# A change to a kernel

A Trainium2 kernel in raw Bass. Each change is traced through the code before it is run; then its result is given, and at the end why.

## The reference

~~~python
import numpy as np
import jax
import jax.numpy as jnp
def _softmax(x, axis=-1):
    return jax.nn.softmax(x, axis=axis)
def _gelu(x):
    return jax.nn.gelu(x, approximate=True)
def _silu(x):
    return jax.nn.silu(x)
def _sigmoid(x):
    return jax.nn.sigmoid(x)
def _layernorm(x, axis=-1, eps=1e-05):
    m = jnp.mean(x, axis=axis, keepdims=True)
    v = jnp.var(x, axis=axis, keepdims=True)
    return (x - m) / jnp.sqrt(v + eps)
def _scatter_add(tgt, idx, src, axis=0):
    return tgt.at[idx].add(src)
def _segment_sum(src, seg, n):
    return jax.ops.segment_sum(src, seg, n)
kernel_name = 'mk_gnn_preln_d1_gnn_r8_6da32f'
def setup_inputs(seed: int=0):
    np.random.seed(seed)
    _w = jnp.asarray
    def _rec_inputs():
        import jax
        import jax.numpy as jnp
        _gk = jax.random.key(seed)
        x = -0.0003713 + 1 * jax.random.normal(jax.random.fold_in(_gk, 1), (6250, 256), jnp.float32)
        _s = jax.random.randint(jax.random.fold_in(_gk, 2), (50000,), 0, 6250, jnp.int32)
        _d = jax.random.randint(jax.random.fold_in(_gk, 3), (50000,), 0, 6250, jnp.int32)
        _loop = jnp.arange(6250, dtype=jnp.int32)
        src = jnp.concatenate([_s, _d, _loop])
        dst = jnp.concatenate([_d, _s, _loop])
        _o = jnp.argsort(dst, stable=True)
        src = src[_o]
        dst = dst[_o]
        edge_attr_2 = -0.000414295 + 0.999828 * jax.random.normal(jax.random.fold_in(_gk, 12), (106250, 2), jnp.float32)
        node_vec1 = jax.random.uniform(jax.random.fold_in(_gk, 13), (6250, 1), jnp.float32, 0.0, 0.999957)
        return (x, src, dst, edge_attr_2, node_vec1)
    x, src, dst, edge_attr_2, node_vec1 = _rec_inputs()
    def _L0_gnn_setup():
        import jax, jax.numpy as jnp
        import numpy as np
        N_NODES = 6250
        N_EDGES = 100000
        D = 256
        EPS = 1e-08
        BN_EPS = 1e-05
        key = jax.random.key(seed)
        ks = jax.random.split(key, 11)
        return {'h': jax.random.normal(ks[0], (N_NODES, D), jnp.float32), 'eig': jax.random.normal(ks[1], (N_EDGES, 2), jnp.float32), 'snorm_n': jax.random.uniform(ks[2], (N_NODES, 1), jnp.float32), 'W1': jax.random.normal(ks[3], (2 * D, D), jnp.float32) * (1.0 / np.sqrt(2 * D)), 'b1': jnp.zeros((D,), jnp.float32), 'W2': jax.random.normal(ks[4], (4 * D, D), jnp.float32) * (1.0 / np.sqrt(4 * D)), 'b2': jnp.zeros((D,), jnp.float32), 'gamma': jnp.ones((D,), jnp.float32), 'beta': jnp.zeros((D,), jnp.float32), 'src': jax.random.randint(ks[5], (N_EDGES,), 0, N_NODES, jnp.int64 if jax.config.jax_enable_x64 else jnp.int32), 'dst': jax.random.randint(ks[6], (N_EDGES,), 0, N_NODES, jnp.int64 if jax.config.jax_enable_x64 else jnp.int32)}
    _L0_gnn_all = _L0_gnn_setup()
    _L0_gnn_in = {k: v for k, v in _L0_gnn_all.items() if k in ('W1', 'b1', 'W2', 'b2', 'gamma', 'beta')}
    del _L0_gnn_all
    return {'x': x, 'src': src, 'dst': dst, 'edge_attr_2': edge_attr_2, 'node_vec1': node_vec1, 'L0_gnn_W1': _L0_gnn_in['W1'], 'L0_gnn_b1': _L0_gnn_in['b1'], 'L0_gnn_W2': _L0_gnn_in['W2'], 'L0_gnn_b2': _L0_gnn_in['b2'], 'L0_gnn_gamma': _L0_gnn_in['gamma'], 'L0_gnn_beta': _L0_gnn_in['beta']}
def reference(x, src, dst, edge_attr_2, node_vec1, L0_gnn_W1, L0_gnn_b1, L0_gnn_W2, L0_gnn_b2, L0_gnn_gamma, L0_gnn_beta):
    import jax
    import jax.numpy as jnp
    def _L0_gnn_ref(h, eig, snorm_n, W1, b1, W2, b2, gamma, beta, src, dst):
        import jax, jax.numpy as jnp
        import numpy as np
        N_NODES = 6250
        N_EDGES = 100000
        D = 256
        EPS = 1e-08
        BN_EPS = 1e-05
        n = h.shape[0]
        seg = lambda x: jax.ops.segment_sum(x, dst, num_segments=n)
        z2 = jnp.concatenate([h[src], h[dst]], axis=1)
        e = z2 @ W1 + b1
        deg = seg(jnp.ones((dst.shape[0],), h.dtype))
        mean_agg = seg(e) / jnp.maximum(deg, 1.0)[:, None]
        w = eig[:, 0]
        s = seg(jnp.abs(w)) + EPS
        wn = w / s[dst]
        dir_av = seg(e * jnp.abs(wn)[:, None])
        dir_dx = jnp.abs(seg(e * wn[:, None]) - h)
        hc = jnp.concatenate([h, mean_agg, dir_av, dir_dx], axis=1)
        out = hc @ W2 + b2
        out = out * snorm_n
        mu = out.mean(axis=0)
        var = jnp.mean((out - mu) ** 2, axis=0)
        out = (out - mu) / jnp.sqrt(var + BN_EPS) * gamma + beta
        out = jax.nn.relu(out)
        out = h + out
        return out
    h = jnp.maximum(_layernorm(x, axis=-1), 0.0)
    x = x + _L0_gnn_ref(h, edge_attr_2, node_vec1, L0_gnn_W1, L0_gnn_b1, L0_gnn_W2, L0_gnn_b2, L0_gnn_gamma, L0_gnn_beta, src, dst)
    return x
_drawn_inputs = setup_inputs
def setup_inputs(seed=0):
    import zlib
    import numpy as np
    out = dict(_drawn_inputs(seed))
    spreads = {'L0_gnn_b1': (0.0, 0.292),
     'L0_gnn_b2': (0.0, 0.1),
     'L0_gnn_gamma': (1.0, 0.2),
     'L0_gnn_beta': (0.0, 0.1)}
    factors = {}
    for name, (base, spread) in spreads.items():
        noise = np.random.default_rng([zlib.crc32(name.encode()), seed]).standard_normal(out[name].shape)
        drawn = base * np.exp(spread * noise) if base else spread * noise
        out[name] = jnp.asarray(drawn.astype(out[name].dtype))
    for name, factor in factors.items():
        out[name] = (out[name] * factor).astype(out[name].dtype)
    return out
~~~

## The kernel

This version passes the check below. Parts that the changes do not touch are left out, as marked.

~~~python
# ... lines 1 to 3 stand in the diff
F32 = mybir.dt.float32
I32 = mybir.dt.int32
U32 = mybir.dt.uint32
ALU = mybir.AluOpType
ACT = mybir.ActivationFunctionType
AX_X = mybir.AxisListType.X
P = 128
# ... lines 11 to 19 stand in the diff
SRC, DST, REL, ONE = 0, 1, 2, 3
SUPER = 4
SEL = SUMS * WINDOW
NORM_EPS = 1e-5
SUM_EPS = 1e-8
def build(nc, x, src, dst, eig, snorm, W1, b1, W2, b2, gamma, beta, out):
    N = x.shape[0]
    E = src.shape[0]
    tiles = -(-E // P)
    groups = -(-tiles // TILES)
    slots = groups * TILES
    units, rest = divmod(groups, GROUPS)
    margin = -(-N // units)
    NB = 2 * margin
    unit_pairs = units // 2
    PARTS = 2 * GROUPS
    last_nb = N - (unit_pairs * NB - margin)
    full, tail_rows = divmod(N, P)
    supers = full // SUPER
    pairs = supers // 2
# ... lines 40 to 51 stand in the diff
    rec_dram = nc.dram_tensor("edge_records", [P, slots, WORDS], F32).ap()
    ctx = ExitStack()
    with ctx:
        def sb(name, shape, dt=F32):
            return ctx.enter_context(nc.sbuf_tensor(name, shape, dt))
        def sem(name):
            return ctx.enter_context(nc.semaphore(name))
        def sems(name, n):
            return [sem(f"{name}{k}") for k in range(n)]
# ... lines 61 to 74 stand in the diff
        b2_t = small[:, 59:61]
        gamma_t = small[:, 61:63]
        beta_t = small[:, 63:65]
# ... lines 78 to 84 stand in the diff
        inv_rows = spread_b[0:2, 0, :]
        ones = h_blk[:, 0, 0:P]
# ... lines 87 to 93 stand in the diff
        x_sb = [lnb[:, k] for k in (0, 1)]
# ... lines 95 to 101 stand in the diff
        raw_i = [raw[:, k * raw_n:(k + 1) * raw_n].bitcast(I32).rearrange("p (r e) -> p r e", r=rows_in) for k in (0, 1)]
# ... lines 103 to 111 stand in the diff
        scratch = plane[5][:, D:D + 4 * SUPER * D].rearrange("p (k m) -> p k m", k=4)
        fin_h = [scratch[:, k].rearrange("p (c n) -> p c n", c=SUPER) for k in (0, 1)]
# ... lines 114 to 116 left out
        def blocks_before_x(s):
            return -(-(s % 4 * STRIDE + SUPER * D + margin) // NB)
# ... lines 119 to 127 stand in the diff
            return spare[0:rows, bass.ds(first, n * D)].rearrange("p (c n) -> p c n", c=n)
        mv = [small[:, 8 * u:8 * u + 8].rearrange("p (c k) -> p c k", k=2) for u in (0, 1)]
# ... lines 130 to 132 left out
        count = small[:, 40:42]
        vote = small[:, 42:43]
        ok = small[:, 43:44]
# ... lines 136 to 143 left out
        gen_rows = ring[:, 0, 0:D]
        gen_sel = ring[:, 1:3, :].rearrange("p a n -> p (a n)")[:, 0:SUMS * P].rearrange("p (v n) -> p v n", v=SUMS)
# ... lines 146 to 154 stand in the diff
        deg_bc = bank[3][:, 0:NB]
        abs_bc = bank[3][:, NB:2 * NB]
# ... lines 157 to 159 left out
        out_ps = bank[5][:, 0:HALVES * NB].rearrange("p (h n) -> p h n", h=HALVES)
# ... lines 161 to 168 left out
        consts = sem("consts")
        grp_consts = sem("grp_consts")
        by_sum_set = sem("by_sum_set")
# ... lines 172 to 211 left out
        grp_kept = sem("grp_kept")
        grp_ready = sem("grp_ready")
        grp_turned = sem("grp_turned")
        added = sem("added")
# ... lines 216 to 228 left out
        blk_done = sem("blk_done")
# ... lines 230 to 251 left out
        def staggered(engine, first, second, after_first=None, after_second=None):
# ... lines 253 to 274 left out
        def edge_loop(engine, unit, part, before_last=None):
            def pair(k, first_block=False):
                for parity in (0, 1):
                    work = None
                    if not known(k, 0):
                        def work(q, parity=parity):
                            if first_block:
                                part(parity * GROUPS + q, 0, 0, margin)
                            else:
                                part(parity * GROUPS + q, k - 1, (k - 1) * NB - margin, NB)
                    unit(2 * k + parity, parity, k, GROUPS, work)
            pair(0)
            pair(1, first_block=True)
            pair(2)
            with engine.Fori(3, unit_pairs - 1) as k:
                pair(k)
            pair(unit_pairs - 1)
            last_pair_done = 0
            tail = [(a, GROUPS) for a in range(2 * unit_pairs, units)] + [(units, rest)] * bool(rest)
            for a, n in tail:
                def work(q, parity=a % 2):
                    part(parity * GROUPS + q, unit_pairs - 1, (unit_pairs - 1) * NB - margin, NB)
                unit(a, a % 2, unit_pairs, n, work)
                last_pair_done += n
            for p in range(last_pair_done, PARTS):
                part(p, unit_pairs - 1, (unit_pairs - 1) * NB - margin, NB)
            if before_last:
                before_last()
            for p in range(PARTS):
                part(p, unit_pairs, unit_pairs * NB - margin, last_nb)
        def known(number, *values):
            return isinstance(number, int) and number in values
# ... lines 307 to 311 left out
        paired = unit_pairs * PARTS
        block = ctx.enter_context(nc.Block())
        @block.sync
        def _(sp):
# ... lines 316 to 360 left out
            def load_block(p, j, start, w):
                if p == 0:
                    if not known(j, 0):
                        sp.wait_ge(diff_ready, j)
                        sp.wait_ge(h_used, j)
                    sp.dma_start(h_blk[:, :, 0:w], h_t_dram[:, :, bass.ds(start, w)].rearrange("h p n -> p h n")
                                 ).then_inc(blk_loaded, 16)
            def load_again(s):
                k, u = divmod(s, 2)
                n, rows = (SUPER, P) if s < supers else (1, tail_rows)
                sp.dma_start(fin_x(k, u, n, rows), super_rows(x, k, u, n, rows)).then_inc(fx_loaded, 16)
            def load_part(p, j, start, w):
                load_block(p, j, start, w)
# ... lines 374 to 385 stand in the diff
            if not x_early:
                load_rest()
            def store(k, u, n, rows):
                sp.wait_ge(fin_ready[u], k + 1)
                carry_waits(sp)
                sp.dma_start(super_rows(out, k, u, n, rows), fin_x(k, u, n, rows)).then_inc(out_stored[u], 16)
            all_supers(sp, store)
            sp.wait_ge(out_stored[0], 16 * (pairs + 1))
            sp.wait_ge(out_stored[1], 16 * pairs)
        @block.gpsimd
        def _(pool):
            pool.memset(raw_i[0][:, full_rb, :], 0).then_inc(edges_cleared, 1)
            pool.memset(raw_i[1][:, full_rb, :], -1).then_inc(edges_cleared, 1)
            pool.memset(eig_sb[:, full_rb, :], 0.0).then_inc(edges_cleared, 1)
# ... lines 400 to 420 stand in the diff
                        pool.memset(table[:, v, h, :], 0.0).then_inc(planes_zeroed, 1)
            def store_a(k, u, n, rows):
# ... lines 423 to 425 left out
            def store_recs():
                pool.wait_ge(recs_ready, 1)
                pool.dma_start(rec_dram, recs).then_inc(recs_stored, 16)
            def zero(p):
                pool.wait_ge(recs_ready, 1)
                pool.memset(plane[p], 0.0).then_inc(edge_planes_zeroed, 1)
# ... lines 432 to 477 left out
            def residual(k, u, n, rows):
                pool.wait_ge(fin_h_ready[u], k + 1)
                to = fin_x(k, u, n, rows)
                pool.tensor_tensor(to, to, fin_h[u][0:rows, 0:n, :], ALU.add).then_inc(xh_ready[u], 1)
            staggered(pool, scale_again, residual)
        @block.tensor
        def _(pe):
            pe.wait_ge(consts, 5)
            def turn_edges():
                fill = 0
                for a in range(3):
                    pe.wait_ge(edges_float, a + 1)
                    for first in range(0, rows_in, 4):
                        if fill >= 4:
                            pe.wait_ge(edges_copied, fill - 3)
                        for r in range(first, min(first + 4, rows_in)):
                            rows = min(P, slots - r * P)
                            last = pe.transpose(bank[fill % 4][:, (r - first) * P:(r - first) * P + rows],
                                                raw_f[a][0:rows, r, :], ident[0:rows, 0:rows])
# ... lines 497 to 503 stand in the diff
                pe.matmul(bank[1][:, 0:1], ones[:, :], vote, start=True, stop=True).then_inc(vote_sum, 1)
            def turn(k, u, n, rows):
                for p in range(2 if n > 1 else 1):
# ... lines 507 to 513 left out
                    last.then_inc(h_turned[u][p], 1)
# ... lines 515 to 529 left out
            with pe.If(fast(pe) == 0):
# ... lines 531 to 540 left out
                pe.wait_ge(gen_added, slots * rounds + 1)
            pe.nop()
# ... lines 543 to 562 stand in the diff
                nodes = bass.ds(start, w)
                if p == 0:
# ... lines 565 to 575 stand in the diff
                    if not known(j, 0):
                        pe.wait_ge(diff_ready, j)
                        pe.wait_ge(sn_ready, j)
                    for v, to in enumerate((deg_bc, abs_bc, w_bc)):
                        pe.matmul(to[:, 0:w], pick(v, SUMS), sums[0:SUMS, nodes], start=True, stop=True,
                                  skip_group_check=True)
                    for v, to in enumerate((inv_deg, sn_inv_bc[:, 1, :])):
                        pe.matmul(to[:, 0:w], pick(v, 2), inv_rows[:, 0:w], start=True, stop=True,
                                  skip_group_check=True)
# ... lines 585 to 606 stand in the diff
                    if q:
# ... lines 608 to 611 left out
                        turn_group(a, q)
# ... lines 613 to 620 stand in the diff
                for c in range(n):
                    for h in range(HALVES):
                        m = c * P if n > 1 else 0
                        last = pe.transpose(bank[2 * u + c // 2][0:rows, (c % 2) * D + h * P:(c % 2) * D + (h + 1) * P],
                                            fin_y[u][:, h, m:m + rows], ident[:, :])
                last.then_inc(y_turned[u], 1)
            all_supers(pe, turn_back)
        @block.scalar
        def _(act):
            act.dma_start(w1a, W1[0:D, :].rearrange("(k p) n -> p k n", p=P)).then_inc(w1a_loaded, 16)
# ... lines 631 to 679 left out
            act.wait_ge(consts, 5)
# ... lines 681 to 685 left out
            act.activation(sums[0:SUMS, EARLY:NP], table[0:SUMS, 0, 0, EARLY:NP], ACT.Copy).then_inc(sums_zeroed, 1)
# ... lines 687 to 689 left out
            def normal_again(k, u, n, rows):
# ... lines 691 to 694 left out
                for c in range(n):
# ... lines 696 to 703 stand in the diff
                    if s == 0:
# ... lines 705 to 714 left out
            def block_part(p, j, start, w):
                if p == 1:
# ... lines 717 to 719 left out
                    for h in range(HALVES):
                        last = act.activation(b_rows[:, h, 0:w], b_ps[:, h, 0:w], ACT.Identity, bias=b1_t[:, h:h + 1])
                    last.then_inc(b_ready, 1)
                if p == 2:
                    if not known(j, 0):
# ... lines 725 to 748 stand in the diff
                act.activation(bn_std, bn_mv[:, :, 1], ACT.Sqrt, bias=eps[:, :]).then_inc(bn_root, 1)
                act.wait_ge(bn_ready, 1)
            def activate(k, u, n, rows):
# ... lines 752 to 754 left out
                for h in range(HALVES):
                    last = act.activation(fin_y[u][:, h, 0:w], table[:, 0, h, m], ACT.Relu, bias=bn_shift[:, h:h + 1],
                                          scale=bn_scale[:, h:h + 1])
                last.then_inc(y_ready[u], 1)
# ... lines 759 to 768 left out
        def _(dve):
            chained = [0]
            def link(ins):
                chained[0] += 1
                ins.then_inc(prep, 1)
# ... lines 774 to 788 stand in the diff
                                              op0=ALU.is_le, op1=ALU.mult))
# ... lines 790 to 810 stand in the diff
                s = 2 * k + u
                dve.wait_ge(x_loaded[u], 16 * (k + 1))
                for c in range(n):
                    last = dve.bn_stats(stats6[0:rows, c, :], x_sb[u][0:rows, c, :])
                last.then_inc(ln_steps, 1)
# ... lines 816 to 819 left out
                last.then_inc(var_ready, 1)
# ... lines 821 to 826 left out
                m = bass.ds(s * SUPER, n) if n > 1 else slice(full, full + 1)
# ... lines 828 to 838 stand in the diff
            dve.wait_ge(prep, 1)
# ... lines 840 to 872 left out
            dve.memset(sums[0:SUMS, 0:EARLY], 0.0).then_inc(sums_zeroed, 1)
            dve.wait_ge(sums_zeroed, 2)
            dve.wait_ge(planes_zeroed, 3)
            dve.wait_ge(edge_planes_zeroed, 3)
# ... lines 877 to 885 stand in the diff
                    with dve.Fori(0, rounds) as r:
# ... lines 887 to 894 left out
                        dve.tensor_single_scalar(gen_nodes, gen_nodes, float(P), ALU.add).then_inc(gen_steps, 1)
                        dve.wait_ge(gen_summed, n + 1)
                        nodes = bass.ds(r * P, P)
# ... lines 898 to 901 left out
                                          ).then_inc(gen_added, 1)
# ... lines 903 to 932 stand in the diff
                dve.wait_ge(blk_steps, j * STEPS + n)
            def value(v, spread, inverse, j, n, nodes, w):
# ... lines 935 to 938 left out
                return dve.tensor_tensor(to, to, inverse[:, 0:w].unsqueeze(1).to_broadcast([P, HALVES, w]), ALU.mult)
# ... lines 940 to 959 stand in the diff
                if p == PARTS:
                    dve.wait_ge(out_done, j + 1)
                    for h in range(HALVES):
                        last = dve.scalar_tensor_tensor(out=table[:, 0, h, nodes], in0=out_ps[:, h, 0:w],
                                                        scalar=b2_t[:, h:h + 1], in1=sn[:, 0:w], op0=ALU.add, op1=ALU.mult)
                    step(j, STEPS, last)
                    for h in range(HALVES):
# ... lines 967 to 973 stand in the diff
                        part(PARTS, j - 1, start - NB, NB)
                part(p, j, start, w)
            def unit(a, parity, pair, n, work):
                final = known(a, (units if rest else units - 1))
# ... lines 978 to 984 stand in the diff
                        add_late(a, parity, q)
                    if work:
# ... lines 987 to 995 stand in the diff
            edge_loop(dve, unit, part_and_finish)
            part(PARTS, unit_pairs, unit_pairs * NB - margin, last_nb)
            chain = [1]
            def bn_link(ins):
                chain[0] += 1
                ins.then_inc(bn_steps, 1)
                dve.wait_ge(bn_steps, chain[0])
            dve.wait_ge(blk_done, unit_pairs + 1)
            for h in range(HALVES):
                last = dve.bn_aggr(bn_mv[:, h, :], bn[:, h, :, :].rearrange("p a k -> p (a k)"))
            last.then_inc(bn_var, 1)
# ... lines 1007 to 1010 left out
            dve.tensor_tensor(bn_shift, beta_t[:, :], bn_shift, ALU.subtract).then_inc(bn_ready, 1)
# ... lines 1012 to 1022 left out
def kernel(**inputs):
# ... lines 1024 to 1028 left out
    for name in _INS:
        a = np.ascontiguousarray(inputs[name])
        arrays[f"in_{name}"] = a
        args.append(nc.dram_tensor(f"in_{name}", a.shape, mybir.dt.from_np(a.dtype), kind="ExternalInput").ap())
# ... lines 1033 to 1037 left out
~~~

## The check

Each version is built for the chip and then run in the instruction-level simulator with its race detector on. The run must end, and the outputs must be finite and agree with the reference within bounds. A version can fail by a data race, a semaphore race, a deadlock, NaN or inf, wrong values, a read of memory that it has not written, or a refusal by the build. The simulator fills memory that was never written with NaN and refuses most reads of bytes that still belong to an earlier tile. The race detector takes semaphore waits and drains, with what follows from them, as order. Queue order serves between TensorE's matmuls and transposes, except in the row-tile case below; on another engine it does not order a compute instruction's write after an earlier compute instruction's read, whatever the distance. It also counts as data races, when nothing orders them, two engines on one PSUM bank and 32-partition quadrant, reads included; two matmuls from different row tiles of one tiling mode into one bank and quadrant; and two Pool instructions in which different Q7 cores both read or both write the same 16 partitions, the cores being counted from each operand's start partition. A wait on an engine's compute instruction covers its earlier compute instructions. Most reads of SBUF or PSUM bytes last written under another tensor's name are refused, padding included.

## Change 1, to the kernel above

~~~diff
--- before.py
+++ after.py
@@ -1,3 +1,4 @@
+import itertools
 from contextlib import ExitStack
 import concourse.bass as bass
 from concourse import mybir
@@ -11,9 +12,13 @@
 D = 256
 HALVES = D // P
 SUMS = 3
-TILES = 3
-WINDOW = 32
-GROUPS = 4
+RUNS = 2
+RUN_TILES = 2
+TILES = RUNS * RUN_TILES
+WINDOW = 21
+COLS = 64
+IOTA = 32
+GROUPS = 3
 RING = GROUPS
 UNIT = GROUPS * TILES
 WORDS = 6
@@ -40,12 +45,13 @@
     rounds = -(-N // P)
     tile_steps = 1 + 2 * rounds
     EARLY = 2048
+    all_runs = groups * RUNS
     NP = -(-max(N + WINDOW, rounds * P, 6 * SUPER * D) // 4) * 4
     rows_in = -(-slots // P)
     full_rb, rest_rows = divmod(E // P, P)
     tail_edges = E % P
     assert full % (2 * SUPER) == 0 and pairs > 3 and 0 < tail_rows and unit_pairs > 4 and 0 < last_nb <= NB
-    assert rows_in == full_rb + 1 and groups <= 512 and HALVES * NB <= 512 and slots * WORDS <= NP
+    assert rows_in == full_rb + 1 and all_runs <= 512 and HALVES * NB <= 512 and slots * WORDS <= NP
     h_t_dram = nc.dram_tensor("h_t", [HALVES, P, (full + 1) * P], F32).ap()
     a_dram = nc.dram_tensor("a_rows", [N, D], F32).ap()
     xh_dram = nc.dram_tensor("x_plus_h", [N, D], F32).ap()
@@ -61,14 +67,14 @@
         table = sb("table", [P, SUMS, HALVES, NP])
         sums = sb("sums", [P, NP])
         ring = sb("ring", [P, RING * TILES, D + 1])
-        grp = sb("grp", [SEL, D + 1])
-        grp_sums = sb("grp_sums", [SEL, SUMS])
-        by_sum = sb("by_sum", [SEL, SUMS])
-        by_node = sb("by_node", [SEL, WINDOW])
+        grp = sb("grp", [P, D + 1])
+        grp_sums = sb("grp_sums", [P, SUMS])
+        by_sum = sb("by_sum", [P, SUMS])
+        by_node = sb("by_node", [P, RUNS * WINDOW])
         w1b = sb("w1b", [P, HALVES, D])
         w2 = sb("w2", [P, 4 * HALVES, D])
         ident = sb("ident", [P, P])
-        nodes_iota = sb("nodes_iota", [P, WINDOW])
+        nodes_iota = sb("nodes_iota", [P, IOTA])
         small = sb("small", [P, 68])
         eps = small[:, 56:57]
         b1_t = small[:, 57:59]
@@ -78,7 +84,7 @@
         flag = small[:, 65:66].bitcast(I32)
         abs_eps = small[0:2, 66:67]
         rec = sb("rec", [P, 2, UNIT, WORDS])
-        sel = sb("sel", [P, 2, TILES, SUMS, WINDOW])
+        sel = sb("sel", [P, 2, TILES, COLS])
         b_rows = sb("b_rows", [P, HALVES, NB])
         h_blk = sb("h_blk", [P, HALVES, NB])
         spread_b = sb("spread_b", [P, HALVES, NB])
@@ -87,7 +93,7 @@
         sn_inv = sb("sn_inv", [P, 2, NB])
         sn, inv_abs = sn_inv[:, 0, :], sn_inv[:, 1, :]
         bn = sb("bn", [P, HALVES, unit_pairs + 1, 6])
-        bases = sb("bases", [1, units + 1, GROUPS], I32)
+        bases = sb("bases", [1, units + 1, GROUPS * RUNS], I32)
         ln_scale = sb("ln_scale", [P, full + 1])
         ln_shift = sb("ln_shift", [P, full + 1])
         lnb = sums[:, 0:6 * SUPER * D].rearrange("p (k c n) -> p k c n", k=6, c=SUPER)
@@ -95,7 +101,7 @@
         h_sb = [lnb[:, k] for k in (2, 3)]
         ht_sb = [lnb[:, k].rearrange("p c n -> p (c n)").rearrange("p (h n) -> p h n", h=HALVES) for k in (4, 5)]
         a_sb = [ring[:, SUPER * k:SUPER * k + SUPER, 0:D] for k in (0, 1)]
-        w1a = sel[:, :, :, :, :].rearrange("p a t v n -> p (a t v n)")[:, 0:HALVES * D].rearrange("p (h n) -> p h n", h=HALVES)
+        w1a = sel[:, :, :, :].rearrange("p a t c -> p (a t c)")[:, 0:HALVES * D].rearrange("p (h n) -> p h n", h=HALVES)
         plane = [table[:, v, h, :] for v in range(SUMS) for h in range(HALVES)]
         raw = plane[3]
         raw_n = rows_in * P
@@ -103,9 +109,9 @@
         raw_f = [raw[:, k * raw_n:(k + 1) * raw_n].rearrange("p (r e) -> p r e", r=rows_in) for k in (2, 3, 4)]
         mask = [plane[4][:, k * slots:(k + 1) * slots] for k in range(3)]
         eig_sb = plane[4][:, 3 * slots:3 * slots + 2 * raw_n].rearrange("p (r e) -> p r e", r=rows_in)
-        thr_i = plane[4][:, 3 * slots + 2 * raw_n:3 * slots + 2 * raw_n + groups].bitcast(I32)
-        iota_i = plane[4][:, 3 * slots + 2 * raw_n + groups:3 * slots + 2 * raw_n + groups + WINDOW].bitcast(I32)
-        assert 3 * slots + 2 * raw_n + groups + WINDOW <= NP and 5 * raw_n <= NP
+        thr_i = plane[4][:, 3 * slots + 2 * raw_n:3 * slots + 2 * raw_n + all_runs].bitcast(I32)
+        iota_i = plane[4][:, 3 * slots + 2 * raw_n + all_runs:3 * slots + 2 * raw_n + all_runs + IOTA].bitcast(I32)
+        assert 3 * slots + 2 * raw_n + all_runs + IOTA <= NP and 5 * raw_n <= NP
         recs = plane[5][:, 0:slots * WORDS].rearrange("p (t k) -> p t k", k=WORDS)
         STRIDE = NP // 4
         spare = table[:, 1:SUMS, :, :].rearrange("p v h n -> p (v h n)")
@@ -119,9 +125,9 @@
         x_at = {}
         for s in sorted(range(supers + 1), key=blocks_before_x):
             needs = blocks_before_x(s)
-            first = 0 if needs <= unit_pairs - 3 else 6 if needs <= unit_pairs - 2 else PARTS + 2
-            g = max([first] + [g + 1 for g in x_at])
-            x_at[g + (g == PARTS + 3)] = s
+            first = 0 if needs <= unit_pairs - 3 else PARTS if needs <= unit_pairs - 2 else PARTS + 2
+            g = max([first] + [g + (len(x_at[g]) == 2) for g in x_at])
+            x_at.setdefault(g, []).append(s)
         assert STRIDE >= SUPER * D and supers == 12 or supers < 12
         def fin_x(k, u, n, rows):
             first = (2 * k + u) * STRIDE
@@ -146,9 +152,9 @@
         gen_nodes = ring[:, 3, 0:P]
         gen_rec = rec[:, 0, 0, :]
         bank = [ctx.enter_context(nc.psum_tensor(f"bank{k}", [P, 512], F32)) for k in range(8)]
-        group_ps = [bank[k][0:SEL, 0:D + 1] for k in (0, 1)]
-        turned_ps = bank[7][:, 0:HALVES * SEL]
-        turned_sums = bank[7][0:SUMS, HALVES * SEL:HALVES * SEL + WINDOW]
+        group_ps = [bank[k][:, 0:D + 1] for k in (0, 1)]
+        turned_ps = bank[7][:, 0:HALVES * P]
+        turned_sums = bank[7][0:SUMS, HALVES * P:HALVES * P + RUNS * WINDOW]
         def pick(v, rows):
             return ident[0:rows, v:v + 1].to_broadcast([rows, P])
         b_ps = bank[2][:, 0:HALVES * NB].rearrange("p (h n) -> p h n", h=HALVES)
@@ -374,12 +380,12 @@
                 if x_early and known(j, unit_pairs - 2, unit_pairs - 1):
                     g = (j - (unit_pairs - 2)) * PARTS + p
                     if g in x_at and g < groups - paired + PARTS:
-                        s = x_at.pop(g)
                         sp.wait_ge(passed, paired - PARTS + g + 1)
-                        sp.wait_ge(blk_done, blocks_before_x(s))
-                        load_again(s)
+                        for s in x_at.pop(g):
+                            sp.wait_ge(blk_done, blocks_before_x(s))
+                            load_again(s)
             def load_rest():
-                for s in x_at.values():
+                for s in itertools.chain(*x_at.values()):
                     sp.wait_ge(blk_done, unit_pairs - 1 if x_early else unit_pairs + 1)
                     load_again(s)
             edge_loop(sp, unit, load_part, load_rest if x_early else None)
@@ -400,21 +406,16 @@
             pool.memset(ident[:, :], 0.0).then_inc(consts, 1)
             pool.memset(ones[:, :], 1.0).then_inc(consts, 1)
             pool.memset(eps[:, :], NORM_EPS).then_inc(consts, 1)
-            pool.iota(iota_i[:, 0:WINDOW], [[1, WINDOW]], base=0, channel_multiplier=0).then_inc(consts, 1)
-            pool.iota(thr_i[:, 0:paired], [[NB, unit_pairs], [0, PARTS]], base=-margin,
+            pool.iota(iota_i[:, 0:IOTA], [[1, IOTA]], base=0, channel_multiplier=0).then_inc(consts, 1)
+            pool.iota(thr_i[:, 0:RUNS * paired], [[NB, unit_pairs], [0, RUNS * PARTS]], base=-margin,
                       channel_multiplier=0).then_inc(thresholds, 1)
             if groups > paired:
-                pool.iota(thr_i[:, paired:groups], [[0, groups - paired]], base=unit_pairs * NB - margin,
+                pool.iota(thr_i[:, RUNS * paired:all_runs], [[0, all_runs - RUNS * paired]], base=unit_pairs * NB - margin,
                           channel_multiplier=0).then_inc(thresholds, 1)
             pool.wait_ge(consts, 4)
             pool.affine_select(out=ident[:, :], in_=ident[:, :], compare_op=ALU.not_equal, fill=1.0, base=0,
                                pattern=[[-1, P]], channel_multiplier=1).then_inc(consts, 1)
             pool.memset(ring[:, :, D], 1.0).then_inc(grp_consts, 1)
-            pool.memset(by_node[:, :], 0.0).then_inc(grp_consts, 1)
-            for v in range(SUMS):
-                pool.wait_ge(grp_consts, 2 + v)
-                pool.affine_select(out=by_node[:, :], in_=by_node[:, :], compare_op=ALU.not_equal, fill=1.0,
-                                   base=-v * WINDOW, pattern=[[-1, WINDOW]], channel_multiplier=1).then_inc(grp_consts, 1)
             for v in range(SUMS):
                 for h in range(HALVES):
                     if v * HALVES + h < 3:
@@ -497,7 +498,7 @@
                         last.then_inc(edges_turned, 1)
                         fill += 1
                 pe.wait_ge(edges_copied, fill)
-                pe.matmul(bank[0][:, 0:groups], ones[0:1, :], recs[0:1, 0:slots:TILES, DST], start=True, stop=True
+                pe.matmul(bank[0][:, 0:all_runs], ones[0:1, :], recs[0:1, 0:slots:RUN_TILES, DST], start=True, stop=True
                           ).then_inc(base_spread, 1)
             def vote_matmul():
                 pe.wait_ge(voted, 1)
@@ -543,20 +544,24 @@
             pe.sem_inc(passed, RING)
             def sum_group(a, parity, q):
                 g = a * GROUPS + q
+                g_parity = (parity + q) % 2
                 if not known(g, 0, 1):
                     pe.wait_ge(grp_kept, g - 1)
                 pe.wait_ge(sel_ready, g + 1)
                 pe.wait_ge(gathered[q], 16 * TILES * (a + 1))
-                for t in range(TILES):
-                    last = pe.matmul(group_ps[q % 2], sel[:, q % 2, t, :, :].rearrange("p v n -> p (v n)"),
-                                     ring[:, q * TILES + t, :], start=(t == 0), stop=(t == TILES - 1))
+                for i in range(RUN_TILES):
+                    for u in range(RUNS):
+                        t = u * RUN_TILES + i
+                        last = pe.matmul(group_ps[g_parity][u * COLS:(u + 1) * COLS, :], sel[:, g_parity, t, :],
+                                         ring[:, q * TILES + t, :], start=(i == 0), stop=(i == RUN_TILES - 1),
+                                         tile_position=(0, u * COLS), skip_group_check=True)
                 last.then_inc(passed, 1)
             def turn_group(a, q):
                 g = a * GROUPS + q
                 pe.wait_ge(grp_ready, g + 1)
-                pe.wait_ge(added, g + 1)
+                pe.wait_ge(added, RUNS * g + 1)
                 for h in range(HALVES):
-                    pe.transpose(turned_ps[:, h * SEL:(h + 1) * SEL], grp[:, h * P:(h + 1) * P], ident[0:SEL, 0:SEL])
+                    pe.transpose(turned_ps[:, h * P:(h + 1) * P], grp[:, h * P:(h + 1) * P], ident[:, :])
                 pe.matmul(turned_sums, grp_sums[:, :], by_node[:, :], start=True, stop=True,
                           skip_group_check=True).then_inc(grp_turned, 1)
             def product(p, j, start, w):
@@ -565,11 +570,10 @@
                     pe.wait_ge(blk_loaded, 16 * j + 16)
                     if not known(j, 0):
                         pe.wait_ge(b_ready, j)
-                if p < 2:
-                    for h in range(HALVES):
-                        last = pe.matmul(b_ps[:, p, 0:w], w1b[:, h, p * P:(p + 1) * P], h_blk[:, h, 0:w],
-                                         start=(h == 0), stop=(h == HALVES - 1), skip_group_check=True)
-                if p == 1:
+                    for ho in range(HALVES):
+                        for h in range(HALVES):
+                            last = pe.matmul(b_ps[:, ho, 0:w], w1b[:, h, ho * P:(ho + 1) * P], h_blk[:, h, 0:w],
+                                             start=(h == 0), stop=(h == HALVES - 1), skip_group_check=True)
                     last.then_inc(b_done, 1)
                 if p == 2:
                     pe.wait_ge(rows_ready, j + 1)
@@ -585,22 +589,31 @@
                     pe.matmul(sn_inv_bc[:, 0, 0:w], pick(SUMS, SUMS + 1), sums[0:SUMS + 1, nodes], start=True, stop=True,
                               skip_group_check=True).then_inc(bc_ready, 1)
                 inputs = [h_blk[:, :, 0:w]] + [table[:, v, :, nodes] for v in range(SUMS)]
-                for i in range(*{2: (0, 2), 3: (2, 4), 4: (4, 7), 5: (7, 10), 6: (10, 13), 7: (13, 16)}.get(p, (0, 0))):
-                    c, h, ho = i // 4, i // 2 % 2, i % 2
-                    if i == 0 and not known(j, 0):
+                for c in {2: [0], 3: [1], 4: [2], PARTS: [3]}.get(p, []):
+                    if c == 0 and not known(j, 0):
                         pe.wait_ge(blk_done, j)
-                    if i == 4:
+                    if c == 1:
                         pe.wait_ge(val_ready, 2 * j + 1)
-                    if i == 8:
+                    if c == 2:
                         pe.wait_ge(val_ready, 2 * j + 2)
-                    if i == 12:
+                    if c == 3:
                         pe.wait_ge(abs_ready, j + 1)
-                    last = pe.matmul(out_ps[:, ho, 0:w], w2[:, c * HALVES + h, ho * P:(ho + 1) * P], inputs[c][:, h, :],
-                                     start=(i == 0), stop=(i >= 14), skip_group_check=True)
-                    if i == 3:
+                    for h in range(HALVES):
+                        for ho in range(HALVES):
+                            last = pe.matmul(out_ps[:, ho, 0:w], w2[:, c * HALVES + h, ho * P:(ho + 1) * P],
+                                             inputs[c][:, h, :], start=(c == 0 and h == 0),
+                                             stop=(c == SUMS and h == HALVES - 1), skip_group_check=True)
+                    if c == 0:
                         last.then_inc(h_used, 1)
-                    if i == 15:
+                    if c == SUMS:
                         last.then_inc(out_done, 1)
+            def product_and_last(p, j, start, w):
+                if p == 0 and not known(j, 0):
+                    if known(j, 1):
+                        product(PARTS, 0, 0, margin)
+                    else:
+                        product(PARTS, j - 1, start - NB, NB)
+                product(p, j, start, w)
             def unit(a, parity, pair, n, work):
                 for q in range(n):
                     sum_group(a, parity, q)
@@ -613,8 +626,9 @@
                     if work:
                         work(q)
             pe.wait_ge(sn_loaded, 16)
-            pe.wait_ge(grp_consts, 5)
-            edge_loop(pe, unit, product)
+            pe.wait_ge(grp_consts, 4)
+            edge_loop(pe, unit, product_and_last)
+            product(PARTS, unit_pairs, unit_pairs * NB - margin, last_nb)
             def turn_back(k, u, n, rows):
                 pe.wait_ge(y_ready[u], k + 1)
                 pe.wait_ge(fin_ready[u], k)
@@ -696,8 +710,8 @@
                     last = act.activation(fin_h[u][0:rows, c, :], of[:, c, :], ACT.Relu,
                                           bias=shift[u][0:rows, c:c + 1], scale=rstd[u][0:rows, c:c + 1])
                 last.then_inc(fin_h_ready[u], 1)
-            h_again = {(unit_pairs - 1, 1): 2, (unit_pairs - 1, 3): 2, (unit_pairs - 1, 4): 2, (unit_pairs - 1, 7): 2,
-                       (unit_pairs, 2): 2, (unit_pairs, 6): 1}
+            h_again = {(unit_pairs - 1, 1): 2, (unit_pairs - 1, 2): 2, (unit_pairs - 1, 3): 2, (unit_pairs - 1, 4): 2,
+                       (unit_pairs, 2): 2, (unit_pairs, 5): 1}
             left = list(range(supers + 1))
             def some_again(n):
                 for s in left[0:n]:
@@ -725,24 +739,24 @@
                         act.wait_ge(blk_done, j)
                     act.wait_ge(bc_ready, j + 1)
                     act.activation(sn_inv[:, :, 0:w], sn_inv_bc[:, :, 0:w], ACT.Copy).then_inc(sn_ready, 1)
-                if p == 6:
+                if p == 5:
                     act.wait_ge(diff_ready, j + 1)
                     diff = table[:, 2, :, bass.ds(start, w)]
                     act.activation(diff, diff, ACT.Abs).then_inc(abs_ready, 1)
-            def keep_group(a, q):
+            def keep_group(a, parity, q):
                 g = a * GROUPS + q
                 act.wait_ge(passed, g + RING + 1)
                 if not known(g, 0):
                     act.wait_ge(grp_turned, g)
-                act.activation(grp[:, :], group_ps[q % 2], ACT.Copy).then_inc(grp_kept, 1)
+                act.activation(grp[:, :], group_ps[(parity + q) % 2], ACT.Copy).then_inc(grp_kept, 1)
                 act.wait_ge(grp_kept, g + 1)
                 act.activation(grp_sums[:, :], by_sum[:, :], ACT.Copy, scale=grp[:, D:D + 1]).then_inc(grp_ready, 1)
             def unit(a, parity, pair, n, work):
                 for q in range(n):
-                    keep_group(a, q)
+                    keep_group(a, parity, q)
                     if work:
                         work(q)
-            act.wait_ge(by_sum_set, 4)
+            act.wait_ge(by_sum_set, 2)
             edge_loop(act, unit, part)
             def finish_stats():
                 act.wait_ge(bn_var, 1)
@@ -774,15 +788,15 @@
                 dve.wait_ge(prep, chained[0])
             rel = recs[:, :, REL]
             def take_records():
-                dve.tensor_copy(nodes_iota[:, :], iota_i[:, 0:WINDOW])
+                dve.tensor_copy(nodes_iota[:, :], iota_i[:, 0:IOTA])
                 dve.memset(recs[:, :, ONE], 1.0)
                 dve.wait_ge(edges_copied, 3 * (-(-rows_in // 4)))
                 dve.scalar_tensor_tensor(out=recs[:, :, ONE + 1], in0=recs[:, :, ONE + 2], scalar=-1.0,
                                          in1=recs[:, :, ONE + 2], op0=ALU.mult, op1=ALU.max)
                 dve.wait_ge(base_spread, 1)
-                link(dve.tensor_tensor(recs[:, :, REL].rearrange("p (g t) -> p g t", t=TILES),
-                                       recs[:, :, DST].rearrange("p (g t) -> p g t", t=TILES),
-                                       bank[0][:, 0:groups].unsqueeze(2).to_broadcast([P, groups, TILES]), ALU.subtract))
+                link(dve.tensor_tensor(recs[:, :, REL].rearrange("p (g t) -> p g t", t=RUN_TILES),
+                                       recs[:, :, DST].rearrange("p (g t) -> p g t", t=RUN_TILES),
+                                       bank[0][:, 0:all_runs].unsqueeze(2).to_broadcast([P, all_runs, RUN_TILES]), ALU.subtract))
             def test_window():
                 link(dve.tensor_single_scalar(mask[0], rel, 0.0, ALU.is_ge))
                 link(dve.scalar_tensor_tensor(out=mask[1], in0=rel, scalar=float(WINDOW - 1), in1=mask[0],
@@ -790,21 +804,22 @@
                 link(dve.tensor_reduce(count[:, 0:1], mask[1], AX_X, ALU.add))
             def cast_votes():
                 dve.wait_ge(thresholds, 2 if groups > paired else 1)
-                link(dve.tensor_copy(mask[0][:, 0:groups], thr_i[:, 0:groups]))
-                link(dve.tensor_tensor(mask[2][:, 0:groups], mask[0][:, 0:groups], bank[0][:, 0:groups], ALU.is_le))
-                link(dve.tensor_reduce(count[:, 1:2], mask[2][:, 0:groups], AX_X, ALU.add))
+                link(dve.tensor_copy(mask[0][:, 0:all_runs], thr_i[:, 0:all_runs]))
+                link(dve.tensor_tensor(mask[2][:, 0:all_runs], mask[0][:, 0:all_runs], bank[0][:, 0:all_runs], ALU.is_le))
+                link(dve.tensor_reduce(count[:, 1:2], mask[2][:, 0:all_runs], AX_X, ALU.add))
                 dve.tensor_tensor(vote, count[:, 0:1], count[:, 1:2], ALU.add).then_inc(voted, 1)
             def set_flag():
                 dve.wait_ge(vote_sum, 1)
-                link(dve.tensor_single_scalar(ok, bank[1][:, 0:1], float(E + P * groups), ALU.is_equal))
+                link(dve.tensor_single_scalar(ok, bank[1][:, 0:1], float(E + P * all_runs), ALU.is_equal))
                 dve.tensor_copy(flag[:, :], ok).then_inc(flag_ready, 1)
                 link(dve.tensor_single_scalar(ok_less_1, ok, -1.0, ALU.add))
                 link(dve.tensor_single_scalar(beyond, ok_less_1, float(-N), ALU.mult))
-                base_f = recs[0:1, 0:slots:TILES, DST]
-                dve.tensor_scalar(bases[:, 0:units, :], base_f[:, 0:units * GROUPS].rearrange("p (i q) -> p i q", q=GROUPS),
+                base_f = recs[0:1, 0:slots:RUN_TILES, DST]
+                per_unit = GROUPS * RUNS
+                dve.tensor_scalar(bases[:, 0:units, :], base_f[:, 0:units * per_unit].rearrange("p (i q) -> p i q", q=per_unit),
                                   ok[0:1, :], beyond[0:1, :], ALU.mult, ALU.add)
                 if rest:
-                    dve.tensor_scalar(bases[:, units, 0:rest], base_f[:, units * GROUPS:groups],
+                    dve.tensor_scalar(bases[:, units, 0:rest * RUNS], base_f[:, units * per_unit:all_runs],
                                       ok[0:1, :], beyond[0:1, :], ALU.mult, ALU.add)
                 dve.tensor_scalar(rel, rel, ok, ok_less_1, ALU.mult, ALU.add).then_inc(recs_ready, 1)
             def statistics(k, u, n, rows):
@@ -828,11 +843,15 @@
                 dve.tensor_copy(ln_scale[0:rows, m], rstd[u][0:rows, 0:n])
                 dve.wait_ge(scale_ready, s + 1)
                 dve.tensor_copy(ln_shift[0:rows, m], shift[u][0:rows, 0:n])
-            dve.memset(by_sum[:, :], 0.0).then_inc(by_sum_set, 1)
+            dve.wait_ge(consts, 5)
+            by_run = ident[:, :].rearrange("p (u c) -> p u c", u=RUNS)[:, :, 0:SEL].rearrange("p u (v n) -> p u v n", v=SUMS)
+            sum_of_run = small[:, 0:RUNS * SUMS].rearrange("p (u v) -> p u v", u=RUNS)
+            dve.tensor_reduce(sum_of_run, by_run, AX_X, ALU.add).then_inc(by_sum_set, 1)
+            dve.tensor_reduce(by_node[:, :].rearrange("p (u n) -> p u n", u=RUNS), by_run.rearrange("p u v n -> p u n v"),
+                              AX_X, ALU.add).then_inc(grp_consts, 1)
             dve.wait_ge(by_sum_set, 1)
-            for v in range(SUMS):
-                dve.memset(by_sum[v * WINDOW:(v + 1) * WINDOW, v:v + 1], 1.0).then_inc(by_sum_set, 1)
-            dve.wait_ge(consts, 5)
+            dve.tensor_tensor(by_sum[:, :], sum_of_run[:, 0, :], sum_of_run[:, 1, :], ALU.add).then_inc(by_sum_set, 1)
+            dve.wait_ge(by_sum_set, 2)
             dve.memset(ln_scale[:, :], 0.0)
             dve.memset(ln_shift[:, :], 0.0).then_inc(prep, 1)
             chained[0] += 1
@@ -877,9 +896,9 @@
             with dve.If(fast(dve) == 0):
                 dve.sem_inc(gen_added, 1)
                 with dve.Fori(0, slots) as t:
-                    for m in range(P // WINDOW):
-                        last = dve.tensor_single_scalar(gen_nodes[:, m * WINDOW:(m + 1) * WINDOW], nodes_iota[:, :],
-                                                        float(m * WINDOW), ALU.add)
+                    for m in range(P // IOTA):
+                        last = dve.tensor_single_scalar(gen_nodes[:, m * IOTA:(m + 1) * IOTA], nodes_iota[:, :],
+                                                        float(m * IOTA), ALU.add)
                     last.then_inc(gen_steps, 1)
                     dve.wait_ge(gen_loaded, 16 * (t + 1))
                     carry_waits(dve)
@@ -903,30 +922,35 @@
                         dve.wait_ge(gen_added, n + 2)
             dve.nop()
             dve.sem_inc(added, 1)
-            base_regs = [[dve.alloc_register(f"base{u}_{q}") for q in range(GROUPS)] for u in (0, 1)]
-            def window(parity, q):
-                return dve.snap(base_regs[parity][q], min_val=0, max_val=N)
+            base_regs = [[dve.alloc_register(f"base{u}_{r}") for r in range(GROUPS * RUNS)] for u in (0, 1)]
+            def window(parity, q, u):
+                return dve.snap(base_regs[parity][q * RUNS + u], min_val=0, max_val=N)
+            for u in (0, 1):
+                dve.memset(sel[:, u, :, SEL:COLS], 0.0).then_inc(grp_consts, 1)
             def select(a, parity, pair, q):
                 g = a * GROUPS + q
                 if q == 0:
                     dve.wait_ge(rec_loaded[parity], 16 * (pair + 1))
                 dve.wait_ge(passed, g + RING - 1)
                 r = rec[:, parity, q * TILES:(q + 1) * TILES, :]
-                s = sel[:, q % 2]
-                dve.tensor_tensor(s[:, :, 0, :], nodes_iota[:, :].unsqueeze(1).to_broadcast([P, TILES, WINDOW]),
+                s = sel[:, (parity + q) % 2, :, 0:SEL].rearrange("p t (v n) -> p t v n", v=SUMS)
+                dve.tensor_tensor(s[:, :, 0, :], nodes_iota[:, 0:WINDOW].unsqueeze(1).to_broadcast([P, TILES, WINDOW]),
                                   r[:, :, REL:REL + 1].to_broadcast([P, TILES, WINDOW]), ALU.is_equal).then_inc(sel_steps, 1)
                 dve.wait_ge(sel_steps, g + 1)
                 dve.tensor_tensor(s[:, :, 1:SUMS, :], s[:, :, 0:1, :].to_broadcast([P, TILES, 2, WINDOW]),
                                   r[:, :, ONE + 1:ONE + 3].unsqueeze(3).to_broadcast([P, TILES, 2, WINDOW]),
                                   ALU.mult).then_inc(sel_ready, 1)
-            def add(a, q, base):
+            def add(a, q, parity):
                 g = a * GROUPS + q
-                nodes = bass.ds(base, WINDOW)
                 dve.wait_ge(grp_turned, g + 1)
-                dve.wait_ge(added, g + 1)
-                dve.tensor_tensor(table[:, :, :, nodes], table[:, :, :, nodes],
-                                  turned_ps.rearrange("p (h v n) -> p v h n", h=HALVES, v=SUMS), ALU.add)
-                dve.tensor_tensor(sums[0:SUMS, nodes], sums[0:SUMS, nodes], turned_sums, ALU.add).then_inc(added, 1)
+                turned = turned_ps.rearrange("p (h u c) -> p h u c", h=HALVES, u=RUNS)
+                for u in range(RUNS):
+                    nodes = bass.ds(window(parity, q, u), WINDOW)
+                    dve.wait_ge(added, RUNS * g + u + 1)
+                    dve.tensor_tensor(table[:, :, :, nodes], table[:, :, :, nodes],
+                                      turned[:, :, u, 0:SEL].rearrange("p h (v n) -> p v h n", v=SUMS), ALU.add)
+                    dve.tensor_tensor(sums[0:SUMS, nodes], sums[0:SUMS, nodes],
+                                      turned_sums[:, u * WINDOW:(u + 1) * WINDOW], ALU.add).then_inc(added, 1)
             STEPS = 9
             def step(j, n, ins):
                 ins.then_inc(blk_steps, 1)
@@ -940,20 +964,20 @@
             def part(p, j, start, w):
                 nodes = bass.ds(start, w)
                 if p == 1:
-                    dve.wait_ge(added, groups + 1 if known(j, unit_pairs) else (j + 1) * PARTS + 1)
+                    dve.wait_ge(added, all_runs + 1 if known(j, unit_pairs) else (j + 1) * (RUNS * PARTS) + 1)
                     if not known(j, 0):
                         dve.wait_ge(bc_ready, j)
                     step(j, 1, dve.tensor_scalar(inv_rows[:, 0:w], sums[0:2, nodes], ident[0:2, 0:1], abs_eps[:, :],
                                                  ALU.max, ALU.add))
                     dve.reciprocal(inv_rows[:, 0:w], inv_rows[:, 0:w]).then_inc(rows_ready, 1)
-                if p == 3:
+                if p == 2:
                     dve.wait_ge(bc_ready, j + 1)
                     dve.wait_ge(b_ready, j + 1)
                     value(0, deg_bc, inv_deg, j, 2, nodes, w).then_inc(val_ready, 1)
-                if p == 4:
+                if p == 3:
                     dve.wait_ge(sn_ready, j + 1)
                     value(1, abs_bc, inv_abs, j, 4, nodes, w).then_inc(val_ready, 1)
-                if p == 5:
+                if p == 4:
                     step(j, 8, value(2, w_bc, inv_abs, j, 6, nodes, w))
                     diff = table[:, 2, :, nodes]
                     dve.tensor_tensor(diff, diff, h_blk[:, :, 0:w], ALU.subtract).then_inc(diff_ready, 1)
@@ -967,7 +991,7 @@
                         last = dve.bn_stats(bn[:, h, bass.ds(j, 1), :].rearrange("p a k -> p (a k)"), table[:, 0, h, nodes])
                     last.then_inc(blk_done, 1)
             def part_and_finish(p, j, start, w):
-                if p == 0 and not known(j, 0):
+                if p == 1 and not known(j, 0):
                     if known(j, 1):
                         part(PARTS, 0, 0, margin)
                     else:
@@ -978,7 +1002,7 @@
                 for q in range(n):
                     select(a, parity, pair, q)
                     if q == 0:
-                        dve.reg_load(base_regs[parity][0:n], bases[0:1, bass.ds(a, 1), 0:n].rearrange("p a k -> p (a k)"))
+                        dve.reg_load(base_regs[parity][0:n * RUNS], bases[0:1, bass.ds(a, 1), 0:n * RUNS].rearrange("p a k -> p (a k)"))
                     add_late(a, parity, q - 2)
                     if final and q == n - 1:
                         add_late(a, parity, q - 1)
@@ -987,9 +1011,9 @@
                         work(q)
             def add_late(a, parity, q):
                 if q >= 0:
-                    add(a, q, window(parity, q))
+                    add(a, q, parity)
                 elif not known(a, 0):
-                    add(a - 1, GROUPS + q, window(1 - parity, GROUPS + q))
+                    add(a - 1, GROUPS + q, 1 - parity)
             dve.wait_ge(small_loaded, 64)
             dve.tensor_single_scalar(abs_eps[:, :], ident[0:2, 1:2], SUM_EPS, ALU.mult).then_inc(bn_steps, 1)
             dve.wait_ge(bn_steps, 1)
~~~

### Trace

1. Hunks in order.
   - Constants: TILES 4 (two runs of two), WINDOW 21, COLS 64, IOTA 32, GROUPS 3; `all_runs` added.
   - Tensors `grp`, `grp_sums`, `by_sum` and `by_node` grow to 128 rows. `sel` becomes [P,2,4,64], `bases` gets 6 columns, and the `w1a`, `thr_i` and `iota_i` views are redone.
   - `x_at` holds lists. `group_ps` takes 128 partitions; `turned_ps` and `turned_sums` take 298 columns of bank 7.
   - SP loads several supers per slot. Pool loses the `by_node` selects and its `grp_consts` incs.
   - PE: column-tiled sums, `turn_group`, regrouped `product`, and the last product moved to the next block.
   - ACT: `h_again`, the abs part and `keep_group` change.
   - DVE: records, votes, `by_sum`/`by_node` by reduce, `sel` memsets, two adds per group, parts renumbered.

2. Shapes. E=106250 gives 831 tiles, 208 groups, 832 slots, units=69, rest=1. margin=91, NB=182, unit_pairs=34, PARTS=6, last_nb=6250-6097=153, paired=204. all_runs=416 is at most 512. NP=max(6271,6272,6144)=6272, and the highest window ends at 6250+21=6271. Plane 4 uses 2496+1792+416+32=4736. All asserts hold.

3. Slot 831 is entirely padding. Could it spoil a base? Bases come from even slots, and slot 830 starts with a real edge. Padding has dst -1, so REL is negative, matches no iota value and is not counted. The vote target E+128*416 agrees with 416 thresholds per partition (408+8).

4. Window and thresholds. A run of 256 edges at mean degree 17 spans about 15 nodes with a spread near 1, so 21 fits. Pair k starts near 180.7k against a threshold of 182k-91. At k=34 that is 6144 against 6097, with a spread of a few nodes there. The fast path should hold, and the general path remains behind it.

5. Column tiling. `group_ps[g_parity][u * COLS:...]` puts run 0 on partitions 0-63 and run 1 on 64-127 with row position 0. `start=(i == 0)` is interleaved across u: does the second start wipe the first group's bits? The Trainium skill's PSUM page bounds the zero region by bank and the quadrants written, so quadrants 0-1 and 2-3 are independent. The row tile is the same, so the row-tile rule is not touched. `last` is the final matmul, and a wait on it covers the earlier ones.

6. Parity. g=3a+q has parity (a+q)%2, which equals `(parity + q) % 2`, since a%2 is the parity for loops and tail (68→0, 69→1). PE waits `grp_kept, g - 1`, so g-2 was copied. `select` waits `passed, g + RING - 1`, meaning groups through g-2 are summed. Both double buffers are safe.

7. The `sel` memsets of columns 63:64 come before any `passed` wait, and `w1a` aliases all 512 columns of `sel`. Do they race with PE reading `w1a`? DVE has earlier passed `dve.wait_ge(sums_zeroed, 2)`, whose second inc is ACT's write of `sums[0:SUMS, EARLY:NP]`. Those bytes hold `ht_sb` (columns 4096-6144), whose transposed rows are the other operand of the W1a product. That write must follow PE's last reads of `ht_sb`. ACT's own waits are left out, but that access is unchanged. The memsets are therefore behind the product.

8. `grp_consts`: one Pool ring memset, one DVE reduce and two DVE memsets make 4; PE waits for 4, the full total. `by_sum_set` gets 2 and ACT waits 2. Bytes: `by_run` reads `ident` after `consts, 5`. `sum_of_run` is small[:,0:6], later `mv`; the `by_sum_set, 2` wait ends its use before statistics. by_node[p,u,n]=1 where p=64u+21v+n, and rows 63 and 127 are zero. `grp` rows 63 and 127 are zero because `sel` column 63 is written. Nothing unwritten is read.

9. `added`: starts at 1, then two per group. `turn_group` waits 2g+1; `add` waits 2g+u+1, so overlapping windows of u=0 and u=1 are ordered. The sums add follows the table add, so its inc covers both. Part 1 waits 12(j+1)+1; by q=1 the previous unit's third group has been added in that same DVE step. The final wait is 417=416+1. Each add has one PSUM input. `reg_load` takes six registers, and their reuse at a+2 follows the adds finished in unit a+1.

10. Block schedule. Could the move deadlock? PE p0 does the last product of j-1 (waits `abs_ready` j, from ACT p5) and b; ACT p1 gives `b_ready`. DVE p1 first finishes j-1 (`out_done` from p0), then gives `rows_ready`. PE p2 broadcasts, and DVE p2 waits `bc_ready` in the same step. PE reaches p2 after sum(s), which needs select(s), already issued by DVE, and after turning s-1, which needs adds through s-2, also before DVE's work. Then c=1 at p3, c=2 at p4, diff at DVE p4 and abs at p5: each producer comes before its consumer.

11. Reuse across blocks. `out_ps` is restarted at p2 after `blk_done` j. `sn_inv` is rewritten by ACT p2 after `blk_done` j, which follows DVE's use of `sn`. `blk_steps`: step 9 of j-1 reaches 9j before step 1 of j, as `part(PARTS, ...)` precedes part 1. The last block: start-NB=5915=33*182-91, correct, and a separate `product(PARTS, unit_pairs, ...)` closes it.

12. `x_at`: needs are 7, 15, 24, 32 for s%4=0..3. Slots: 0:[0,4], 1:[8,12], 2:[1,5], 3:[9,2], 4:[6,10], 6:[3,7], 7:[11]. All are below 208-204+6=10, so all load early. Slot 6 waits `passed` 205 and `blk_done` 32, both already reachable. ACT's first call at (33,1) works on supers 0 and 1, issued in block 32. The `fx_loaded` wait lines are left out. `h_again` still sums to 11.

13. Bank 7 grows from 224 to 298 columns. Lines placing `w_bc`, `inv_deg` and `sn_inv_bc` are left out; NB is unchanged at 182.

14. Weighing: no fault found. The riskiest new access is the early `sel` memset over `w1a`, closed by `dve.wait_ge(sums_zeroed, 2)`. Residual doubt lies with the hidden `fx_loaded` waits. The forecast is a pass.

Verdict before the run: it passes the check (chance of passing: 77 in 100).

### Result

The version gave wrong values.

~~~text
output 0 (6250, 256): relative error 1.089e-01 (under 2e-2 is asked for); farthest at (6170, 101): 4.249935150146484 for 0.9110007286071777
~~~

## Trying a fix

The message gives finite wrong values, farthest at (6170, 101). Column 101 belongs to `ho` 0. Both halves of `out_ps` lie in bank 5 on the same 128 partitions. In `product`, the new `start=(c == 0 and h == 0)` is true for two matmuls: `ho` 0, then `ho` 1. As the Trainium skill's PSUM page states, the second start clears the whole bank's written-bits in its quadrants. The next matmul, `h` 1 with `ho` 0, therefore overwrites the `h` 0 product. Columns 0 to 127 lose one of eight input products in every block, before batch normalization. The old `start=(i == 0)` fired once. The repair restores one start per bank. `b_ps` needs no change because its first half finishes before the second starts; `group_ps` interleaves in different quadrants.

~~~diff
--- before.py
+++ after.py
@@ -602,5 +602,5 @@
                         for ho in range(HALVES):
                             last = pe.matmul(out_ps[:, ho, 0:w], w2[:, c * HALVES + h, ho * P:(ho + 1) * P],
-                                             inputs[c][:, h, :], start=(c == 0 and h == 0),
+                                             inputs[c][:, h, :], start=(c == 0 and h == 0 and ho == 0),
                                              stop=(c == SUMS and h == HALVES - 1), skip_group_check=True)
                     if c == 0:
~~~

The first matmul clears bank 5's bits. The `ho` 1 matmul then finds clear bits and overwrites its own columns, and all later ones accumulate, so both halves keep eight products. No wait, count or byte range changes. Both halves still end with a stop at `c == SUMS`, `h` 1, and group checks are already skipped. The remaining risk is a second numerical fault hidden by this one, such as in the new windows or the bank 7 layout. Chance of passing: 93 in 100.

The patched version passed the check.

The pass confirms that the second start spoiled `out_ps`; it was not run on a chip. That only output columns 0 to 127 were wrong was not run separately. The patch cures the fault by leaving one start per block in bank 5. It adds no wait and gives up no part of the change. The code shows no other place to mend: `b_ps` and `group_ps` keep their flags.

## Why change 1 failed

The Trainium skill's PSUM page gives the deciding rule: of two groups open at once in one bank and quadrant, only the first matmul issued may start, and the groups must use disjoint columns. Before the change, `i == 0` named that one matmul, so half 1 overwrote on clear bits. On trn2 the page reports the lost partial sum as measured, with no error raised, so a chip would be harmed too.

The trace in hindsight. No step checked the new start flag in `product`. Step 1 calls it "regrouped `product`", and step 11 says only "`out_ps` is restarted at p2 after `blk_done` j", which tests the order against the previous block's reads and assumes one restart per block. Step 5 asked exactly the right question, "does the second start wipe the first group's bits?", but only of `group_ps`, where different quadrants answer it.

The diff showed the change: the removed condition was true once in 16 matmuls, while the new one does not name `ho`, the inner loop, and so is true twice. The definition of `out_ps` puts both halves in one bank: 2 × 182 = 364 fp32 columns, 1456 of its 2048 bytes.

Step 7's claim that the memsets are "therefore behind the product" is an inference through ACT waits that are not printed. Step 14's "no fault found" was false; the patched version differs from the failing one only in the start condition.

To carry over. When a rewrite of a matmul loop changes a start condition, count how many matmuls per bank and quadrant now start. If two accumulation groups interleave there, only the first matmul issued may start.
